# A change to a kernel

A Trainium2 kernel in raw Bass. Each change is traced through the code before it is run; then its result is given, and at the end why.

## The inputs

The reference program's inputs, by name, type and shape:

~~~text
x: float32 [4, 512, 512]
ctx_1024: float32 [4, 512, 256]
g_xattn: float32 [2]
g_ffn: float32 [2]
L0_xattn_in_proj_w: float32 [512, 256]
L0_xattn_conv_w: float32 [512, 4]
L0_xattn_conv_b: float32 [512]
L0_xattn_x_proj_w: float32 [48, 512]
L0_xattn_dt_proj_w: float32 [512, 16]
L0_xattn_dt_proj_b: float32 [512]
L0_xattn_A_log: float32 [512, 16]
L0_xattn_D: float32 [512]
L0_ffn_gate_weight: float32 [16, 512]
L0_ffn_expert_bias: float32 [16]
L0_ffn_gate_proj: float32 [16, 256, 512]
L0_ffn_up_proj: float32 [16, 256, 512]
L0_ffn_down_proj: float32 [16, 512, 256]
L0_ffn_shared_gate: float32 [256, 512]
L0_ffn_shared_up: float32 [256, 512]
L0_ffn_shared_down: float32 [512, 256]
L1_xattn_in_proj_w: float32 [512, 256]
L1_xattn_conv_w: float32 [512, 1, 4]
L1_xattn_conv_b: float32 [512]
L1_xattn_x_proj_w: float32 [48, 512]
L1_xattn_dt_proj_w: float32 [512, 16]
L1_xattn_dt_proj_b: float32 [512]
L1_xattn_A_log: float32 [512, 16]
L1_xattn_D: float32 [512]
L1_ffn_base_w: float32 [512, 512]
L1_ffn_base_b: float32 [512]
L1_ffn_router_w: float32 [8, 512]
L1_ffn_router_b: float32 [8]
L1_ffn_lora_A: float32 [8, 512, 16]
L1_ffn_lora_B: float32 [8, 16, 512]
~~~

## The kernel

This version passes the check below. Parts that the changes do not touch are left out, as marked.

~~~python
from contextlib import ExitStack
import concourse.bass as bass
from concourse import mybir
F32 = mybir.dt.float32
I32 = mybir.dt.int32
U32 = mybir.dt.uint32
ALU = mybir.AluOpType
ACT = mybir.ActivationFunctionType
AX = mybir.AxisListType
P = 128
NB, L, D = 4, 512, 512
DM, NS, DR, DC = 256, 16, 16, 4
ET, QT, KC = D // P, L // P, DM // P
NT = NB * QT
NE, TOPK, NGRP, GKEEP, SCALING = 16, 4, 4, 2, 2.5
GSZ = NE // NGRP
INNER = 256
IT = INNER // P
TILE = 256
RT = TILE // P
CHUNKS = (NB * L * TOPK + NE * (P - 1)) // P
FULL, HALF = 32, 15
NTILE = FULL + HALF
WGU = ET * INNER
WPK = 2 * WGU + IT * D
# ... lines 26 to 29 left out
C_CB, C_DB, C_D, C_A = DC, DC + 1, DC + 2, DC + 3
STAGES = 2 * NB
HS = 2 * NS
# ... lines 33 to 36 left out
TPS = -(-NTILE // (STAGES - FIRST_B))
KINDS = [j % 3 == 1 and j > 1 for j in range(NTILE)]
assert sum(KINDS) == HALF and CHUNKS <= RT * FULL + HALF and HALF >= NE - 1
BLOCKS = [1 if k else RT for k in KINDS]
DONE = [sum(BLOCKS[:j]) for j in range(NTILE + 1)]
NCH = RT * FULL + HALF
PAIRS = TOPK * NT
# ... lines 44 to 49 stand in the diff
    with ExitStack() as ctx:
        def sb(name, shape, dt=F32):
            return ctx.enter_context(nc.sbuf_tensor(name, shape, dt))
        def sem(name):
            return ctx.enter_context(nc.semaphore(name))
        X = sb("x_res", [P, NT, D])
        Y = sb("y_scan", [P, NB, ET, L])
        DEL = sb("delta", [P, 2, ET, L])
        DU = sb("du", [P, 2, ET, L])
        DA = sb("decay", [P, 2, 2, L])
        W = sb("state", [P, 4, 2, L])
        BC = sb("bc_rows", [P, 4, 2, L])
        SW = sb("softplus_tmp", [P, ET, L])
        ZS = sb("z_gate", [P, QT, D])
        YSB = sb("expert_out", [P, RT, D])
        HB = sb("hidden", [P, 2, 2 * TILE])
        MW = sb("expert_w", [P, 2, WPK])
        CTX = sb("ctx_t", [P, KC, L])
        INW = sb("in_w", [P, KC, D])
        XPW = sb("xproj_w", [P, 2, ET, DR + 2 * NS])
        DTW = sb("dt_w", [DR + 2 * NS, D])
        CH = sb("chan", [P, 2, ET, CHC])
        AN = sb("neg_a", [P, 2, ET, NS])
        XDBL = sb("x_dbl", [DR + 2 * NS, L])
        ID = sb("ident", [P, P])
        US = sb("upper", [P, P])
        ON = sb("ones", [P, P])
        TRI = sb("tri", [P, NE, NE])
        GW = sb("router_w", [P, ET, NE])
        EB = sb("expert_bias", [P, NE])
        TG = sb("tanh_gates", [P, 4])
        RB = sb("router1_b", [P, E1])
        MV = sb("mean_var", [P, QT, 2])
        RS = sb("rstd", [P, QT])
        NBI = sb("neg_mean_rstd", [P, QT])
        SC = sb("scores", [P, QT, NE])
        RK = sb("rank", [P, NT, NE])
# ... lines 87 to 94 stand in the diff
            return ap.rearrange("p a b -> p (a b)")
        ST = SM[:, 7, 0:QT * 6].rearrange("p (q s) -> p q s", s=6)
        XN, XNT = Y[:, 2], Y[:, 3]
        T1, T2 = flat(ZS[:, 0:2]), flat(ZS[:, 2:4])
        IDX = SEL[:, :, :].rearrange("p t e -> p (t e)")[:, 0:NCH].bitcast(I32)
        FREE = MW[:, 1, 4 * L:]
# ... lines 101 to 114 stand in the diff
        BB = SW[:, 0, :]
        DAS = [DA[:, 0], DA[:, 1]] + [
            MW[:, 1, a * 2 * L:(a + 1) * 2 * L].rearrange("p (m n) -> p m n", m=2) for a in range(2)]
        XN1, XNT1 = [DEL[:, 0], DEL[:, 1]], [DU[:, 0], DU[:, 1]]
        MID, MIDT = BC[:, 0, 0:1].rearrange("p a (q n) -> p (a q) n", q=QT), BC[:, 1, 0]
# ... lines 120 to 133 stand in the diff
        ld_x = [sem(f"ld_x{b}") for b in range(NB)]
        ld_inw, ld_dtw, ld_ffn1 = sem("ld_inw"), sem("ld_dtw"), sem("ld_ffn1")
        ctx_in, bc_stored = sem("ctx_in"), sem("bc_stored")
        bc_in = [sem(f"bc_in{u}") for u in range(BODY)]
# ... lines 138 to 145 stand in the diff
        e_ready, w1_ready, corr_ready, ln_ready = sem("e_ready"), sem("w1_ready"), sem("corr_ready"), sem("ln_ready")
        relu_added, bias_ready, bias_added = sem("relu_added"), sem("bias_ready"), sem("bias_added")
        delta_ready, seed_ready, du_ready = sem("delta_ready"), sem("seed_ready"), sem("du_ready")
        da_ready, mulb_done, scan_done = sem("da_ready"), sem("mulb_done"), sem("scan_done")
        mulc_done, w_free, y_half, y4_ready = sem("mulc_done"), sem("w_free"), sem("y_half"), sem("y4_ready")
        var_ready, std_step, std_ready, zn_ready, zs_ready = sem("var_ready"), sem("std_step"), sem("std_ready"), sem("zn_ready"), sem("zs_ready")
        yg_done, yt_done, xacc = sem("yg_done"), sem("yt_done"), sem("xacc")
        xn_ready, xnt_done, xnt_ready = sem("xn_ready"), sem("xnt_done"), sem("xnt_ready")
        router_done, sc_ready, ranked = sem("router_done"), sem("sc_ready"), sem("ranked")
        counted, counts_read, slots_ready = sem("counted"), sem("counts_read"), sem("slots_ready")
        split_ready, placed, rowhot, chunkhot = sem("split_ready"), sem("placed"), sem("rowhot"), sem("chunkhot")
        indexed, index_ready = sem("indexed"), sem("index_ready")
        shgu_done, shsil_ready, shh_ready, shdown_done, shacc = (
            sem("shgu_done"), sem("shsil_ready"), sem("shh_ready"), sem("shdown_done"), sem("shacc"))
# ... lines 160 to 166 stand in the diff
            return PS[:, et] if s == 0 else PRE[et % 2]
        def dt_bank(s, et):
            return (PRE[0], AUX[0])[et % 2] if s == FIRST_B else pre_bank(s, et)
        def rows_of(j):
            if j % 2 == 0:
                return ZS[:, 0:RT]
            return Y[:, 3, 0:RT] if j < SWAP else CTX[:, :, :]
        def chunk_of(j):
            halves = sum(KINDS[:j])
            return RT * FULL + halves if KINDS[j] else RT * (j - halves)
        def expert_at(j):
            return chunk_of(j) - RT * FULL + FULL if KINDS[j] else chunk_of(j) // RT
        def out_bank(j, r):
            return PS[:, 2 + (DONE[j] + r) % 2]
        def rows_in(j):
            return 16 * sum(BLOCKS[i] for i in range(j % 2, j + 1, 2))
# ... lines 183 to 188 left out
        def place(s, i, c):
# ... lines 190 to 203 left out
        def _(sp):
# ... lines 205 to 222 left out
            def load_unit(s, k):
                sp.wait_ge(mulc_done, HS * s + k + 1 - BODY + PRE_MULC)
                load_rows(s, k % NS, k % BODY)
            def load_pair(s, i, u):
                if s == FIRST_B and i == 0:
                    sp.wait_ge(mulc_done, HS * s + u + 1 - BODY + PRE_MULC)
                else:
                    sp.wait_ge(mulc_done, HS * s + i * HPT + 2 * u + PRE_MULC - HPT + 2)
                load_rows(s, i * BODY + u, u)
            def load_tile_w(j, slot):
                if j >= 2:
                    sp.wait_ge(y_done, DONE[j - 1])
                at = expert_at(j)
# ... lines 236 to 245 stand in the diff
            for layer in range(2):
                sp.dma_start(CH[:, layer], t[f"chan{layer}"].rearrange("(e p) n -> p e n", p=P)).then_inc(ld_chan, 16)
                sp.dma_start(XPW[:, layer], t[f"xprojT{layer}"].rearrange("(e p) n -> p e n", p=P)).then_inc(ld_proj, 16)
            sp.dma_start(TG[:, :], t["gates"][0, :].partition_broadcast(P)).then_inc(ld_small, 16)
            sp.dma_start(GW[:, :, :], t["gwT"].rearrange("(k p) n -> p k n", p=P)).then_inc(ld_small, 16)
            sp.dma_start(EB[:, :], t["ebias"][0, :].partition_broadcast(P)).then_inc(ld_small, 16)
            sp.dma_start(RB[:, :], t["rb"][0, :].partition_broadcast(P)).then_inc(ld_small, 16)
# ... lines 253 to 258 stand in the diff
                    load_layer_dt(1)
                sp.wait_ge(bc_stored, 16 * (s + 1))
                for k in range(HS):
                    load_unit(s, k)
                    if k == HPT + 1:
                        load_ctx(s + 2)
                        if s == NB - 2:
                            load_layer_in(1)
# ... lines 267 to 272 stand in the diff
                if k == HPT + 1:
                    load_ctx(NB + 2)
# ... lines 275 to 282 stand in the diff
                for u in range(BODY):
                    m = TPS * (s - FIRST_B) + i * BODY + u
                    if u == 0:
# ... lines 286 to 288 left out
                    elif s + 1 < STAGES:
                        if u == 1:
                            sp.wait_ge(bc_stored, 16 * (s + 2))
                        load_pair(s + 1, 0, u - 1)
                    if m == 0:
                        sp.wait_ge(scan_done, HS * FIRST_B + PRE_SCAN)
# ... lines 295 to 302 stand in the diff
            for s in range(FIRST_B, STAGES):
                for i in range(TURNS):
                    if i == TURNS - 1 and s + 2 < STAGES:
                        load_ctx(s + 2)
                    tile_turn(s, i)
            sp.wait_ge(y_done, DONE[NTILE])
            for i in range(2):
                sp.wait_ge(tw_in[i], 16 * ((NTILE - i) // 2))
# ... lines 311 to 316 stand in the diff
                sp.wait_ge(x_final, QT * (b + 1))
                sp.dma_start(out_t[b], X[:, b * QT:(b + 1) * QT, :]).then_inc(out_stored, 16)
            for q in range(QT):
                sp.wait_ge(x_final, QT * (NB - 1) + q + 1)
                sp.dma_start(out_t[NB - 1][:, q, :], X[:, (NB - 1) * QT + q, :]).then_inc(out_stored, 16)
            sp.wait_ge(out_stored, 16 * (NB - 1 + QT))
        @block.gpsimd
        def _(pool):
# ... lines 325 to 335 left out
            def mul_c(s, i, c):
# ... lines 337 to 342 left out
                nc.gpsimd.tensor_tensor(W[:, c % 4], W[:, c % 4], bcast2(BC[:, u, 1, :]), ALU.mult).then_inc(mulc_done, 1)
# ... lines 344 to 349 left out
            def step_relu(s, h):
# ... lines 351 to 353 left out
                nc.gpsimd.tensor_tensor(sw, sw, two(Y[:, yslot(s)], h), ALU.add).then_inc(relu_added, 1)
# ... lines 355 to 369 left out
            def gather_rows(j):
                if j >= 2:
                    pool.wait_ge(xt_done, 2 * (j - 1))
                if j == SWAP + 1:
                    pool.wait_ge(inproj_done, ET * STAGES)
                for r in range(BLOCKS[j]):
                    at = chunk_of(j) + r
# ... lines 377 to 386 stand in the diff
                    if i == 3 and c == 6:
                        pool.wait_ge(shgu_done, IT * NB)
                        gather_rows(1)
            for s in range(FIRST_B, STAGES):
                for i in range(TURNS):
# ... lines 392 to 399 stand in the diff
                                step_corr(s + 1, c % 2)
                            if n == 13:
                                step_relu(s + 1, c % 2)
                            if n == 14:
                                step_sum(s + 1, c % 2)
            def add_bias(b):
                pool.wait_ge(bias_ready, 1)
# ... lines 407 to 425 stand in the diff
                for et in (2 * pair, 2 * pair + 1):
                    conv_tap_one(s, et)
            def conv_tap_one(s, et):
                if s >= 2:
                    act.wait_ge(scan_done, HS * (s - 1) + PRE_SCAN)
                act.wait_ge(inproj_done, ET * s + et + 1)
                nc.scalar.activation(DU[:, s % 2, et, :], pre_bank(s, et), ACT.Identity, bias=CH[:, lay(s), et, C_CB:C_CB + 1],
                                     scale=CH[:, lay(s), et, DC - 1:DC]).then_inc(tap_first, 1)
            def conv_silu(s):
                act.wait_ge(conv_step, 3 * ET * (s + 1))
                nc.scalar.activation(flat(DU[:, s % 2]), flat(DU[:, s % 2]), ACT.Silu).then_inc(u_ready, ET)
# ... lines 437 to 439 left out
            def x_dbl(s):
# ... lines 441 to 444 left out
                nc.scalar.activation(XDBL[:, :], PRE[0][0:DR + 2 * NS, :], ACT.Copy).then_inc(xdbl_ready, 1)
# ... lines 446 to 450 left out
            def step_abs_one(s, et):
                if 2 <= s < NB + 2:
                    act.wait_ge(yt_done, QT * (s - 1))
                elif s == NB + 2:
                    act.wait_ge(indexed, ROUNDS)
# ... lines 456 to 460 left out
                nc.scalar.activation(Y[:, yslot(s), et, :], dt_bank(s, et), ACT.Relu, bias=bias).then_inc(dt_read, 1)
            def step_exp(s):
                act.wait_ge(dt_read, ET * (s + 1))
                dl, sw = flat(DEL[:, s % 2]), flat(SW[:, :, :])
                nc.scalar.activation(dl, dl, ACT.Exp, scale=-1.0).then_inc(e_ready, 2)
# ... lines 466 to 471 left out
            def step_log(s):
                act.wait_ge(corr_ready, 2 * (s + 1))
                nc.scalar.activation(flat(DEL[:, s % 2]), flat(DEL[:, s % 2]), ACT.Ln, bias=1.0).then_inc(ln_ready, 2)
            def two(t, h):
                return flat(t[:, 2 * h:2 * h + 2])
            def exp_half(s, h):
                act.wait_ge(dt_read, ET * s + 2 * (h + 1))
                nc.scalar.activation(two(DEL[:, s % 2], h), two(DEL[:, s % 2], h), ACT.Exp, scale=-1.0).then_inc(e_ready, 1)
# ... lines 480 to 492 left out
            def seed_half(s, h):
                act.wait_ge(relu_added, 2 * (s + 1))
                act.wait_ge(u_ready, ET * (s + 1))
                for et in (2 * h, 2 * h + 1):
                    ins = nc.scalar.activation(Y[:, yslot(s), et, :], DU[:, s % 2, et, :], ACT.Identity,
                                               scale=CH[:, lay(s), et, C_D:C_D + 1])
                ins.then_inc(seed_ready, 1)
            def z_gate(f):
                act.wait_ge(zn_ready, 2 * f + 1)
                b = f % NB
                for q in range(QT):
                    ins = nc.scalar.activation(ZS[:, q, :], X[:, b * QT + q, :], ACT.Silu, bias=NBI[:, q:q + 1],
                                               scale=RS[:, q:q + 1])
                ins.then_inc(zs_ready, 1)
            def norm(f, xn):
# ... lines 508 to 510 left out
                for q in range(QT):
                    nc.scalar.activation(xn[:, q, :], X[:, (f % NB) * QT + q, :], ACT.Identity, bias=NBI[:, q:q + 1],
                                         scale=RS[:, q:q + 1]).then_inc(xn_ready, 1)
# ... lines 514 to 519 left out
            def rstd_exp(v):
                act.wait_ge(std_step, v + 1)
                nc.scalar.activation(RS[:, :], RS[:, :], ACT.Exp, scale=-0.5).then_inc(std_ready, 1)
            def decay(s, i, c):
                n = da_slots(s, i)
                state, half, _ = place(s, i, c)
                act.wait_ge(scan_done, i * HPT + (HS * s + c + 1 + PRE_SCAN - n))
                for m in range(2):
                    et = 2 * half + m
                    ins = nc.scalar.activation(DAS[c % n][:, m, 1:], DEL[:, s % 2, et, 1:], ACT.Exp,
                                               scale=AN[:, lay(s), et, state:state + 1])
                ins.then_inc(da_ready, 1)
            def keep_half(s):
                act.wait_ge(w_free, HS * s + NS + PRE_W)
                nc.scalar.activation(flat(Y[:, yslot(s), 0:2]), flat(PS[:, 0:2]), ACT.Copy).then_inc(y_half, 1)
            def mark_rows(n):
                act.wait_ge(split_ready, 1)
                if n >= 3:
                    act.wait_ge(indexed, n - 2)
                act.wait_ge(xn_stored, 16 * NB)
                hot = ROWHOT[n % 3]
                for c in range(PPR):
                    at = c % TOPK * NT + PPR // TOPK * n + c // TOPK
                    ins = nc.scalar.activation(hot[:, c, :], COUNT1, ACT.Abs, bias=NROW1[:, at:at + 1])
                ins.then_inc(placed, 1)
                act.wait_ge(placed, n + 1)
                for a in range(PPR // TOPK):
                    g = PPR // TOPK * n + a
                    own = flat(hot[:, TOPK * a:TOPK * a + TOPK, :])
                    ins = nc.scalar.activation(own, own, ACT.Relu, bias=ROWID[:, g:g + 1], scale=NROWID[:, g:g + 1])
                ins.then_inc(rowhot, 1)
            def norm_t(f, xnt, ks):
                for k in ks:
# ... lines 553 to 555 left out
                    nc.scalar.activation(xnt[:, k, :], AUX[k % 2], ACT.Copy).then_inc(xnt_ready, 1)
            def route_exp(f):
                act.wait_ge(router_done, f + 1)
                nc.scalar.activation(SC[:, :, :], AUX[0][:, 0:QT * NE].rearrange("p (q e) -> p q e", e=NE), ACT.Exp,
                                     scale=-1.0).then_inc(sc_ready, 1)
            def shared_tanh(b, it):
# ... lines 562 to 564 left out
                nc.scalar.activation(HB[:, it, :], AUX[0], ACT.Tanh, scale=0.5).then_inc(shsil_ready, 1)
            def tile_rows(j, h):
# ... lines 567 to 569 left out
                n = P * BLOCKS[j]
                nc.scalar.activation(XST[:, 2 * h:2 * h + 2, 0:n], XT[:, h, :, 0:n], ACT.Copy).then_inc(xst_ready, 1)
            def tile_tanh(j, it):
                act.wait_ge(gu_done, j * 2 + it + 1)
                if j >= 2:
                    act.wait_ge(y_done, DONE[j - 1])
# ... lines 576 to 586 stand in the diff
            nc.scalar.activation(TG[:, 2:3], TG[:, 2:3], ACT.Copy, scale=0.5).then_inc(tg_ready, 1)
            act.wait_ge(ld_chan, 32)
            for layer in range(2):
                nc.scalar.activation(AN[:, layer], CH[:, layer, :, C_A:C_A + NS], ACT.Exp).then_inc(a_ready, 1)
            act.wait_ge(a_ready, 2)
            nc.scalar.activation(AN[:, :, :, :], AN[:, :, :, :], ACT.Copy, scale=-1.0).then_inc(a_ready, 1)
# ... lines 593 to 675 left out
            step_exp(p)
            for c in range(4, HPT):
                decay(s, 3, c)
# ... lines 679 to 684 stand in the diff
                p = s + 1
                for u in range(BODY):
                    n = i * BODY + u
# ... lines 688 to 738 left out
            nc.scalar.activation(BB, BB, ACT.Copy, scale=TG[:, 3:4]).then_inc(bias_ready, 1)
            for b in range(NB + 1):
# ... lines 741 to 743 left out
                if l >= 0:
                    act.wait_ge(shift_ready, l + 1)
                    nc.scalar.activation(SM[:, 1, 0:QT * E1], SM[:, 0, 0:QT * E1], ACT.Exp).then_inc(exp_ready, 1)
# ... lines 747 to 758 left out
        def _(pe):
            def in_proj(s, pair):
# ... lines 761 to 764 left out
                for et in (2 * pair, 2 * pair + 1):
                    if pair and s:
                        pe.wait_ge(conv_step, 3 * ET * s + 4 + et - 1)
                    for k in range(KC):
                        mm = nc.tensor.matmul(pre_bank(s, et), INW[:, k, et * P:(et + 1) * P], CTX[:, k, :],
                                              start=(k == 0), stop=(k == KC - 1))
                    mm.then_inc(inproj_done, 1)
            def in_one(s, et):
# ... lines 773 to 776 left out
                for k in range(KC):
                    mm = nc.tensor.matmul(pre_bank(s, et), INW[:, k, et * P:(et + 1) * P], CTX[:, k, :],
# ... lines 779 to 782 left out
            def x_some(s, ets):
                pe.wait_ge(ld_proj, 32)
                for et in ets:
                    pe.wait_ge(u_ready, ET * s + et + 1)
                    mm = nc.tensor.matmul(PRE[0][0:DR + 2 * NS, :], XPW[:, lay(s), et, :], DU[:, s % 2, et, :],
# ... lines 788 to 809 left out
            def sum_state(s, i, c):
                if i == 2 and c == 0:
                    sum_skip(s, 1)
                pe.wait_ge(mulc_done, i * HPT + (HS * s + c + 1 + PRE_MULC))
                for m in range(2):
                    mm = nc.tensor.matmul(PS[:, m], ID[:, :], W[:, c % 4, m, :],
                                          start=False, stop=True, skip_group_check=True)
                mm.then_inc(w_free, 1)
            def y_transposes(f, y, lts):
                pe.wait_ge(yg_done, f + 1)
                for lt in lts:
                    if lt >= 2:
                        pe.wait_ge(xacc, QT * f + lt - 1)
                    for et in range(ET):
                        mm = nc.tensor.transpose(AUX[lt % 2][:, et * P:(et + 1) * P], y[:, et, lt * P:(lt + 1) * P], ID[:, :])
                    mm.then_inc(yt_done, 1)
            def norm_transposes(f, xn, ks):
                pe.wait_ge(xn_ready, QT * (f + 1))
                for k in ks:
                    if k >= 2:
                        pe.wait_ge(xnt_ready, ET * f + k - 1)
                    for q in range(QT):
                        mm = nc.tensor.transpose(AUX[k % 2][:, q * P:(q + 1) * P], xn[:, q, k * P:(k + 1) * P], ID[:, :])
                    mm.then_inc(xnt_done, 1)
            def route(f):
                pe.wait_ge(xnt_ready, ET * (f + 1))
                for q in range(QT):
                    for k in range(ET):
                        mm = nc.tensor.matmul(AUX[0][:, q * NE:(q + 1) * NE], XNT[:, k, q * P:(q + 1) * P], GW[:, k, :],
                                              start=(k == 0), stop=(k == ET - 1))
                mm.then_inc(router_done, 1)
            def shared_in(b, it):
# ... lines 842 to 846 left out
                for g in range(2):
                    for k in range(ET):
                        at = g * WGU + k * INNER + it * P
                        mm = nc.tensor.matmul(AUX[g], MW[:, 0, at:at + P], XNT[:, k, :], start=(k == 0), stop=(k == ET - 1))
                mm.then_inc(shgu_done, 1)
            def shared_out(b, qs):
                pe.wait_ge(shh_ready, IT * (b + 1))
                for q in qs:
                    for it in range(IT):
                        at = 2 * WGU + it * D
                        mm = nc.tensor.matmul(AUX[q % 2], HB[:, it, q * P:(q + 1) * P], MW[:, 0, at:at + D],
                                              start=(it == 0), stop=(it == IT - 1))
                    mm.then_inc(shdown_done, 1)
            def tile_transposes(j, h):
# ... lines 861 to 863 left out
                for k in range(2):
                    for r in range(BLOCKS[j]):
                        at = (2 * h + k) * P
                        mm = nc.tensor.transpose(XT[:, h, k, r * P:(r + 1) * P], rows_of(j)[:, r, at:at + P], ID[:, :])
                mm.then_inc(xt_done, 1)
            def index_round(n):
# ... lines 870 to 876 stand in the diff
                u, n = j, P * BLOCKS[j]
                pe.wait_ge(tw_in[u % 2], 16 * (j // 2 + 1))
                pe.wait_ge(xst_ready, 2 * j + 2)
                for it in range(IT):
                    pe.wait_ge(h_ready, j * 2 + (it - 1 + PRE_H))
                    for g in range(2):
                        for k in range(ET):
                            at = g * WGU + k * INNER + it * P
                            mm = nc.tensor.matmul(PS[:, it, g * TILE:g * TILE + n], MW[:, u % 2, at:at + P],
                                                  XST[:, k, 0:n], start=(k == 0), stop=(k == ET - 1))
                    mm.then_inc(gu_done, 1)
            def tile_out(j, it):
                u = j
                pe.wait_ge(h_ready, j * 2 + (it + 1 + PRE_H))
                for r in range(BLOCKS[j]):
                    if it == 0 and DONE[j] + r >= 2:
                        pe.wait_ge(yev, DONE[j] + r - 1)
                    at = 2 * WGU + it * D
                    mm = nc.tensor.matmul(out_bank(j, r), HT[:, u % 2, it, r * P:(r + 1) * P], MW[:, u % 2, at:at + D],
                                          start=(it == 0), stop=(it == IT - 1))
                    if it == IT - 1:
                        mm.then_inc(y_done, 1)
            pe.sem_inc(w_free, PRE_W)
# ... lines 900 to 906 left out
            for s in range(FIRST_B):
# ... lines 908 to 913 left out
                for c in range(HPT):
                    sum_state(s, 0, c)
                    if c == 1 and f >= 0:
                        if g >= 0:
                            pe.wait_ge(shacc, QT * g + 2)
# ... lines 919 to 934 left out
                for c in range(HPT):
                    sum_state(s, TURNS - 1, c)
                    if c == 1 and f >= 0:
                        if g >= 0:
                            pe.wait_ge(shacc, QT * (g + 1))
# ... lines 940 to 1051 left out
        def _(dve):
            steps = [0]
            def link(ins):
                steps[0] += 1
                ins.then_inc(dve_step, 1)
                dve.wait_ge(dve_step, steps[0])
# ... lines 1058 to 1104 left out
            def stats(b):
                for q in range(QT):
                    ins = nc.vector.bn_stats(ST[:, q, :], X[:, b * QT + q, :])
                link(ins)
                for q in range(QT):
                    ins = nc.vector.bn_aggr(MV[:, q, :], ST[:, q, :])
# ... lines 1111 to 1121 left out
            def scan_add(f, lts, gate):
                for lt in lts:
                    dve.wait_ge(yt_done, QT * f + lt + 1)
                    xr = X[:, (f % NB) * QT + lt, :]
# ... lines 1126 to 1131 left out
            def rank_of(out, m, n, tri, s1=T1, s2=T2):
# ... lines 1133 to 1135 left out
                own = m.unsqueeze(3).to_broadcast([P, QT, n, n])
# ... lines 1137 to 1141 left out
            def route(b):
# ... lines 1143 to 1180 left out
                nc.vector.tensor_tensor(cw, cw, tot.unsqueeze(2).to_broadcast([P, QT, NE]), ALU.mult).then_inc(ranked, 1)
            def slots():
# ... lines 1183 to 1186 left out
                count, rows = SM[:, 6, 0:NTILE], SM[:, 5, 0:NE]
# ... lines 1188 to 1224 left out
                over_t = lambda v: v.unsqueeze(1).to_broadcast([P, NT, NE])
                link(nc.vector.tensor_tensor(ex, ci, ct, ALU.subtract))
                slot = T2[:, 0:n2].rearrange("p (t e) -> p t e", e=NE)
                away = T2[:, n2:2 * n2].rearrange("p (t e) -> p t e", e=NE)
# ... lines 1229 to 1234 left out
                slk = SM[:, 1:1 + TOPK, 0:NT]
                parts = [T1[:, k * n2:(k + 1) * n2].rearrange("p (t e) -> p t e", e=NE) for k in range(TOPK)]
                def of_rank(out, v):
                    for k in range(TOPK):
                        ins = nc.vector.scalar_tensor_tensor(out=parts[k], in0=RK[:, :, :], scalar=float(k), in1=v,
                                                             op0=ALU.is_equal, op1=ALU.mult)
                    link(ins)
                    for k in range(TOPK):
# ... lines 1243 to 1249 stand in the diff
                link(nc.vector.scalar_tensor_tensor(out=at(NROW1), in0=at(CHUNK1), scalar=float(P), in1=slk, op0=ALU.mult,
                                                    op1=ALU.subtract))
                nc.vector.tensor_scalar(CHUNK1, CHUNK1, 1.0, None, ALU.add)
                link(nc.vector.tensor_scalar(NROW1, NROW1, -1.0, None, ALU.add))
                ends = T1[:, 0:(NTILE) * NE].rearrange("p (j e) -> p j e", e=NE)
                nc.vector.tensor_tensor(ends[:, 0:FULL, :], upto.unsqueeze(1).to_broadcast([P, FULL, NE]),
                                        count[:, 0:FULL].unsqueeze(2).to_broadcast([P, FULL, NE]), ALU.is_lt)
                link(nc.vector.tensor_tensor(ends[:, FULL:, :], upto2.unsqueeze(1).to_broadcast([P, HALF, NE]),
                                             count[:, 0:HALF].unsqueeze(2).to_broadcast([P, HALF, NE]), ALU.is_lt))
# ... lines 1259 to 1276 stand in the diff
                dve.wait_ge(bc_in[u], 16 * row_loads(s, i, c))
                dve.wait_ge(scan_done, HS * s + i * HPT + c + PRE_SCAN)
                nc.vector.tensor_tensor(drive(s), DU[:, s % 2, 2 * h:2 * h + 2, :], bcast2(BC[:, u, 0, :]),
                                        ALU.mult).then_inc(mulb_done, 1)
            def scan(s, i, c):
                k = HS * s + i * HPT + c
                dve.wait_ge(mulb_done, k + 1)
                dve.wait_ge(da_ready, k + 1)
                dve.wait_ge(w_free, k + PRE_W - 3)
                nc.vector.tensor_tensor_scan(flat(W[:, c % 4]), flat(DAS[c % da_slots(s, i)]), flat(drive(s)), 0.0, ALU.mult,
# ... lines 1287 to 1290 left out
            def add_y(s, k):
                dve.wait_ge(mulc_done, HS * s + k + 1 + PRE_MULC)
                dve.wait_ge(w_free, HS * s + k - 1 + PRE_W)
                y = Y[:, yslot(s), 2 * (k % 2):2 * (k % 2) + 2, :]
                nc.vector.tensor_tensor(y, y, W[:, k % 4], ALU.add).then_inc(w_free, 1)
# ... lines 1296 to 1309 left out
            def shared_add(b, qs):
                for q in qs:
                    dve.wait_ge(shdown_done, QT * b + q + 1)
                    xr = X[:, b * QT + q, :]
                    nc.vector.scalar_tensor_tensor(out=xr, in0=AUX[q % 2], scalar=TG[:, 2:3], in1=xr, op0=ALU.mult,
                                                   op1=ALU.add).then_inc(shacc, 1)
# ... lines 1316 to 1318 left out
                nc.vector.memset(da, 0.0).then_inc(zeroed, 1)
            nc.vector.memset(NEG1[:, :], -1.0).then_inc(zeroed, 1)
            dve.wait_ge(masks, 6)
# ... lines 1322 to 1328 stand in the diff
            for pair in range(2):
                conv(0, pair)
            step_round(0)
# ... lines 1332 to 1335 left out
            for s in range(FIRST_B):
                f, p, g = s - 1, s + 1, s - 2
                for c in range(HPT):
# ... lines 1339 to 1341 left out
                    if c == 3:
                        if f >= 0:
                            dve.wait_ge(w_free, HS * s + PRE_W)
# ... lines 1345 to 1387 left out
            slots()
# ... lines 1389 to 1395 left out
                    shared_add(f, (2, 3))
            for c in range(HPT):
                unit(s, 3, c)
# ... lines 1399 to 1406 stand in the diff
            delta_u(p, 0)
            def tile_turn(s, i, prep):
                for u in range(BODY):
                    j = TPS * (s - FIRST_B) + i * BODY + u - 1
                    for h in range(2):
# ... lines 1412 to 1416 left out
                        elif s > FIRST_B:
                            add_y(s - 1, HS - 2 + c)
# ... lines 1419 to 1429 left out
            dve.wait_ge(w_free, HS * FIRST_B + PRE_W)
            for s in range(FIRST_B, STAGES):
                for i in range(TURNS):
# ... lines 1433 to 1450 stand in the diff
                dve.wait_ge(mid_done, b + 1)
                for h in range(2):
                    ins = nc.vector.tensor_tensor(v8(0)[:, 2 * h:2 * h + 2, :], MIDL[h][:, :, E1 * RANK1:],
                                                  RB[:, :].unsqueeze(1).to_broadcast([P, 2, E1]), ALU.add)
                link(ins)
                m = SM[:, 2, 0:QT]
                link(nc.vector.reduce_max(m, v8(0), AX.X))
                nc.vector.tensor_tensor(v8(0), v8(0), over_e(m), ALU.subtract).then_inc(shift_ready, 1)
            def lora_gates(b):
                m = SM[:, 2, 0:QT]
                dve.wait_ge(exp_ready, b + 1)
                link(nc.vector.reduce_sum(m, v8(1), AX.X))
                link(nc.vector.reciprocal(m, m))
                link(nc.vector.tensor_tensor(v8(1), v8(1), over_e(m), ALU.mult))
                rank_of(v8(3), v8(1), E1, TRI[:, 0:E1, 0:E1], flat(SW[:, 1:2]), flat(SW[:, 2:3]))
                link(nc.vector.tensor_scalar(v8(3), v8(3), 2.0, None, ALU.is_lt))
                link(nc.vector.tensor_tensor(v8(3), v8(3), v8(1), ALU.mult))
                link(nc.vector.reduce_sum(m, v8(3), AX.X))
                link(nc.vector.reciprocal(m, m))
# ... lines 1470 to 1474 left out
                for h in range(2):
                    gates = v8(3)[:, 2 * h:2 * h + 2, :].unsqueeze(3).to_broadcast([P, 2, E1, RANK1])
                    ins = nc.vector.tensor_tensor(by_expert(MID[:, 2 * h:2 * h + 2, :]),
                                                  by_expert(MIDL[h][:, :, 0:E1 * RANK1]), gates, ALU.mult)
                ins.then_inc(midg_ready, 1)
            def lora_add(b):
                dve.wait_ge(bias_added, b + 1)
                for q in range(QT):
                    dve.wait_ge(ffn_done, QT * b + q + 1)
                    xr = X[:, b * QT + q, :]
                    nc.vector.scalar_tensor_tensor(out=xr, in0=PS[:, q], scalar=TG[:, 3:4], in1=xr, op0=ALU.mult,
                                                   op1=ALU.add).then_inc(x_final, 1)
# ... lines 1487 to 1493 stand in the diff
                    lora_logits(l)
                if b < NB:
# ... lines 1496 to 1498 left out
                if b < NB:
                    scan_gate(f, Y[:, b], flat(Y[:, b]))
# ... lines 1501 to 1506 left out
def _layouts(a):
# ... lines 1508 to 1520 left out
    def packed(gate, up, down):
        n = gate.shape[0]
        rows = [w.transpose(0, 2, 1).reshape(n, ET, P, INNER).transpose(0, 2, 1, 3).reshape(n, P, WGU) for w in (gate, up)]
        rows.append(down.transpose(0, 2, 1).reshape(n, IT, P, D).transpose(0, 2, 1, 3).reshape(n, P, IT * D))
        return np.concatenate(rows, axis=2)
# ... lines 1526 to 1549 left out
~~~

## The check

Each version is built for the chip and then run in the instruction-level simulator with its race detector on. The run must end, and the outputs must be finite and agree with the reference within bounds. A version can fail by a data race, a semaphore race, a deadlock, NaN or inf, wrong values, a read of memory that it has not written, or a refusal by the build. The simulator fills memory that was never written with NaN and refuses most reads of bytes that still belong to an earlier tile.

## Change 1, to the kernel above

~~~diff
--- before.py
+++ after.py
@@ -44,6 +44,7 @@
 PPR = 8
 ROUNDS = PAIRS // PPR
 SWAP = 24
+SPARE = 2 * P
 BIG = 3.0e38
 PRE_SCAN, PRE_MULC, PRE_W, PRE_H = 4, 8, 4, 2
 def build(nc, t):
@@ -87,8 +88,8 @@
         CW = sb("route_w", [P, NT, NE])
         SEL = sb("selected", [P, NT, NE])
         SM = sb("small", [P, 8, QT * NE])
-        SLU = sb("slots", [P, TOPK, NT], U32)
-        CWK = sb("slot_w", [P, TOPK, NT])
+        SLOTW = sb("slot_w", [P, NCH])
+        PLACE = sb("place", [P, RT])
         TE = sb("tile_expert", [P, NTILE], I32)
         NEG1 = sb("minus_one", [P, 1])
         def flat(ap):
@@ -101,14 +102,14 @@
         COUNT1 = FREE[:, 0:P]
         ROWID, NROWID, NROW1 = FREE[:, P:P + NT], FREE[:, P + NT:P + 2 * NT], FREE[:, P + 2 * NT:P + 2 * NT + PAIRS]
         CHUNK1 = SM[:, 5, 0:PAIRS]
+        CWK, SHARE = SM[:, 1:1 + TOPK, 0:NT], FREE[:, 2 * P - 32:2 * P - 32 + PAIRS]
         ROWHOT = [v.rearrange("p (c r) -> p c r", r=P) for v in (flat(XN[:, 0:2]), flat(XN[:, 2:4]), T1)]
-        CHUNKHOT = [v.rearrange("p (t k j) -> p t k j", k=TOPK, j=NCH) for v in (
-            flat(YSB[:, :, :])[:, 0:PPR * NCH], T2[:, 0:PPR * NCH], FREE[:, 2 * L - PPR * NCH:2 * L])]
+        HOTS = [flat(Y[:, 3])[:, i * TOPK * 2 * NCH:(i + 1) * TOPK * 2 * NCH] for i in range(3)] + [
+            flat(YSB[:, :, :])[:, 0:TOPK * 2 * NCH], T2[:, 0:TOPK * 2 * NCH], FREE[:, 2 * L - TOPK * 2 * NCH:2 * L]]
+        CHUNKHOT = [v.rearrange("p (k a j) -> p k a j", k=TOPK, a=2) for v in HOTS]
         XST = flat(ZS[:, RT:QT]).rearrange("p (k r) -> p k r", k=ET)
         HT = HB[:, :, :].rearrange("p s (i r) -> p s i r", i=IT)
-        GK = [W[:, 0:2].rearrange("p a b n -> p (a b) n"), W[:, 2:4].rearrange("p a b n -> p (a b) n"),
-              DA[:, :, :, :].rearrange("p a b n -> p (a b) n"),
-              MW[:, 1, 0:QT * D].rearrange("p (q n) -> p q n", q=QT)]
+        OUT = [YSB, X[:, 0:RT]]
         BW = MW[:, 0, 0:ET * D].rearrange("p (k n) -> p k n", k=ET)
         LA = MW[:, 0, ET * D:ET * D + ET * MR].rearrange("p (k n) -> p k n", k=ET)
         LB = MW[:, 1, QT * D:QT * D + D]
@@ -120,14 +121,13 @@
         PS = ctx.enter_context(nc.psum_tensor("banks", [P, 8, 512], F32))
         PRE = [PS[:, 4], PS[:, 5]]
         AUX = [PS[:, 6], PS[:, 7]]
-        INDEX = PRE[1][:, 0:NCH]
+        INDEX = PRE[1][:, 0:2 * NCH]
         MIDL = [bank[:, 0:2 * MR].rearrange("p (q m) -> p q m", m=MR) for bank in (PRE[0], AUX[0])]
         XT = PS[:, 0:2].rearrange("p a (k r) -> p a k r", k=ET // 2)
         bc_d = nc.dram_tensor("bc_d", (STAGES, 2 * NS, L), F32, kind="Internal").ap()
-        xn_d = nc.dram_tensor("xn_d", (NB * L, D), F32, kind="Internal").ap()
-        ys_d = nc.dram_tensor("ys_d", (NCH * P, D), F32, kind="Internal").ap()
-        ys_c = ys_d.rearrange("(c p) n -> p c n", p=P)
-        xn_t = xn_d.rearrange("(b q p) n -> b p q n", p=P, q=QT)
+        xn_d = nc.dram_tensor("xn_d", (SPARE + NB * L, D), F32, kind="Internal").ap()
+        acc_d = nc.dram_tensor("acc_d", (SPARE + NB * L, D), F32, kind="Internal").ap()
+        xn_t, acc_t = [v[SPARE:, :].rearrange("(b q p) n -> b p q n", p=P, q=QT) for v in (xn_d, acc_d)]
         x_t = t["x"].rearrange("b (q p) n -> b p q n", p=P)
         out_t = t["out"].rearrange("b (q p) n -> b p q n", p=P)
         ld_chan, ld_proj, ld_small, ld_shared = sem("ld_chan"), sem("ld_proj"), sem("ld_small"), sem("ld_shared")
@@ -138,8 +138,9 @@
         xn_stored = sem("xn_stored")
         xs_in = [sem(f"xs_in{i}") for i in range(2)]
         tw_in = [sem(f"tw_in{i}") for i in range(2)]
-        ys_stored, out_stored = sem("ys_stored"), sem("out_stored")
-        gathered = [sem(f"gathered{q}") for q in range(QT)]
+        added, out_stored = sem("added"), sem("out_stored")
+        spare_stored, acc_stored = sem("spare_stored"), sem("acc_stored")
+        acc_in = [sem(f"acc_in{q}") for q in range(QT)]
         masks, zeroed, a_ready, tg_ready, counts = sem("masks"), sem("zeroed"), sem("a_ready"), sem("tg_ready"), sem("counts")
         inproj_done, tap_first, conv_step, u_ready = sem("inproj_done"), sem("tap_first"), sem("conv_step"), sem("u_ready")
         xproj_done, xdbl_ready, dt_done, dt_read = sem("xproj_done"), sem("xdbl_ready"), sem("dt_done"), sem("dt_read")
@@ -160,7 +161,7 @@
         xt_done, xst_ready, gu_done, sil_ready, h_ready = (
             sem("xt_done"), sem("xst_ready"), sem("gu_done"), sem("sil_ready"), sem("h_ready"))
         hg_ready, y_done, yev, dve_step = sem("hg_ready"), sem("y_done"), sem("yev"), sem("dve_step")
-        combined, exp_ready, shift_ready = sem("combined"), sem("exp_ready"), sem("shift_ready")
+        exp_ready, shift_ready = sem("exp_ready"), sem("shift_ready")
         mid_done, midg_ready, midt_done, midt_ready, ffn_done, x_final = (
             sem("mid_done"), sem("midg_ready"), sem("midt_done"), sem("midt_ready"), sem("ffn_done"), sem("x_final"))
         def pre_bank(s, et):
@@ -236,10 +237,9 @@
                 e = sp.value_load(TE[0:1, at:at + 1], min_val=0, max_val=NE - 1)
                 sp.dma_start(MW[:, slot, :], t["moe_w"][bass.ds(e, 1), :, :].rearrange("a p n -> p (a n)")
                              ).then_inc(tw_in[slot], 16)
-            def store_tile(j):
-                sp.wait_ge(yev, DONE[j + 1])
-                at, n = chunk_of(j), BLOCKS[j]
-                sp.dma_start(ys_c[:, at:at + n, :], YSB[:, 0:n, :]).then_inc(ys_stored, 16)
+            def store_sum(b):
+                sp.wait_ge(shacc, QT * (b + 1))
+                sp.dma_start(acc_t[b], X[:, b * QT:(b + 1) * QT, :]).then_inc(acc_stored, 16)
             load_layer_in(0)
             load_ctx(0)
             load_layer_dt(0)
@@ -253,6 +253,8 @@
             for b in range(NB):
                 sp.dma_start(X[:, b * QT:(b + 1) * QT, :], x_t[b]).then_inc(ld_x[b], 16)
             sp.dma_start(MW[:, 0, :], t["moe_w"][NE]).then_inc(ld_shared, 16)
+            for rows in (xn_d, acc_d):
+                sp.dma_start(rows[0:SPARE, :], t["x"][0, 0:SPARE, :]).then_inc(spare_stored, 16)
             load_ctx(1)
             for s in range(NB):
                 if s == NB - 1:
@@ -267,6 +269,8 @@
                 if s:
                     sp.wait_ge(xn_ready, QT * s)
                     sp.dma_start(xn_t[s - 1], XN).then_inc(xn_stored, 16)
+                if s >= 2:
+                    store_sum(s - 2)
             sp.wait_ge(bc_stored, 16 * FIRST_B)
             for k in range(HS):
                 load_unit(NB, k)
@@ -275,8 +279,10 @@
                 if k == 2 * HPT - 1:
                     sp.wait_ge(xn_ready, QT * NB)
                     sp.dma_start(xn_t[NB - 1], XN).then_inc(xn_stored, 16)
+                    store_sum(NB - 2)
                 if k == HS - 4:
-                    sp.wait_ge(slots_ready, 2)
+                    store_sum(NB - 1)
+                    sp.wait_ge(slots_ready, 1)
                     sp.wait_ge(shdown_done, QT * NB)
                     load_tile_w(0, 0)
             def tile_turn(s, i):
@@ -295,8 +301,6 @@
                         sp.wait_ge(indexed, ROUNDS)
                     if m + 1 < NTILE:
                         load_tile_w(m + 1, (m + 1) % 2)
-                    if m:
-                        store_tile(m - 1)
             sp.wait_ge(bc_stored, 16 * (FIRST_B + 1))
             for u in range(BODY - 1):
                 load_pair(FIRST_B, 0, u)
@@ -311,6 +315,10 @@
             sp.dma_start(BW, t["base_wT"].rearrange("(k p) n -> p k n", p=P)).then_inc(ld_ffn1, 16)
             sp.dma_start(LA, t["loraA"].rearrange("(k p) n -> p k n", p=P)).then_inc(ld_ffn1, 16)
             sp.dma_start(LB, t["loraB"]).then_inc(ld_ffn1, 16)
+            sp.wait_ge(added, 16 * NCH)
+            for b in range(NB):
+                for q in range(QT):
+                    sp.dma_start(X[:, b * QT + q, :], acc_t[b][:, q, :]).then_inc(acc_in[q], 16)
             sp.wait_ge(du_ready, 2 * STAGES)
             sp.dma_start(BB, t["base_b"][0, :].partition_broadcast(P)).then_inc(ld_ffn1, 16)
             for b in range(NB - 1):
@@ -377,10 +385,20 @@
                     nc.gpsimd.indirect_dma_start(
                         out=rows_of(j)[:, r, :], out_offset=None, in_=xn_d,
                         in_offset=bass.IndirectOffsetOnAxis(ap=IDX[:, at:at + 1], axis=0)).then_inc(xs_in[j % 2], 16)
+            def add_rows(j):
+                pool.wait_ge(yev, DONE[j + 1])
+                if j:
+                    pool.wait_ge(added, 16 * DONE[j])
+                for r in range(BLOCKS[j]):
+                    at = chunk_of(j) + r
+                    nc.gpsimd.indirect_dma_start(
+                        out=acc_d, out_offset=bass.IndirectOffsetOnAxis(ap=IDX[:, at:at + 1], axis=0),
+                        in_=OUT[j % 2][:, r, :], in_offset=None, compute_op=ALU.add).then_inc(added, 16)
             for i in range(TURNS):
                 for c in range(HPT):
                     mul_c(NB, i, c)
                     if i == 3 and c == 4:
+                        pool.wait_ge(spare_stored, 32)
                         pool.wait_ge(xn_stored, 16 * NB)
                         pool.wait_ge(index_ready, 1)
                         gather_rows(0)
@@ -392,8 +410,12 @@
                     for c in range(HPT):
                         mul_c(s, i, c)
                         m = TPS * (s - FIRST_B) + i * BODY + c // 2
+                        if m == 0 and c == 0:
+                            pool.wait_ge(acc_stored, 16 * NB)
                         if c % 2 == 0 and m + 2 < NTILE:
                             gather_rows(m + 2)
+                        if c % 2 and m >= 2:
+                            add_rows(m - 2)
                         n = i * BODY + c // 2
                         if s + 1 < STAGES:
                             if n == 12:
@@ -407,19 +429,9 @@
                 pool.wait_ge(xn_ready, QT * (NB + b + 1))
                 xr = X[:, b * QT:(b + 1) * QT, :]
                 nc.gpsimd.tensor_tensor(xr, xr, BB.unsqueeze(1).to_broadcast([P, QT, D]), ALU.add).then_inc(bias_added, 1)
-            pool.wait_ge(w_free, HS * STAGES + PRE_W)
-            pool.wait_ge(ys_stored, 16 * NTILE)
-            for g in range(NT):
-                b, q = g // QT, g % QT
-                if b:
-                    pool.wait_ge(combined, TOPK * QT * (b - 1) + (TOPK - 1) * QT + q + 1)
-                for k in range(TOPK):
-                    nc.gpsimd.indirect_dma_start(
-                        out=GK[q][:, k, :], out_offset=None, in_=ys_d,
-                        in_offset=bass.IndirectOffsetOnAxis(ap=SLU[:, k, g:g + 1], axis=0)).then_inc(gathered[q], 16)
-                if q == QT - 1 and b:
-                    add_bias(b - 1)
-            add_bias(NB - 1)
+            add_rows(NTILE - 1)
+            for b in range(NB):
+                add_bias(b)
         @block.scalar
         def _(act):
             def conv_tap(s, pair):
@@ -576,11 +588,13 @@
                 n = P * BLOCKS[j]
                 nc.scalar.activation(HT[:, j % 2, it, 0:n], PS[:, it, 0:n], ACT.Tanh, scale=0.5).then_inc(sil_ready, 1)
             def tile_out(j):
-                if j:
-                    act.wait_ge(ys_stored, j * 16)
+                if j >= 2:
+                    act.wait_ge(added, 16 * DONE[j - 1])
                 for r in range(BLOCKS[j]):
                     act.wait_ge(y_done, DONE[j] + r + 1)
-                    nc.scalar.activation(YSB[:, r, :], out_bank(j, r), ACT.Copy).then_inc(yev, 1)
+                    at = chunk_of(j) + r
+                    nc.scalar.activation(OUT[j % 2][:, r, :], out_bank(j, r), ACT.Copy, scale=SLOTW[:, at:at + 1]
+                                         ).then_inc(yev, 1)
             act.wait_ge(ld_small, 16 * 4)
             nc.scalar.activation(TG[:, :], TG[:, :], ACT.Tanh).then_inc(tg_ready, 1)
             act.wait_ge(tg_ready, 1)
@@ -679,6 +693,8 @@
                 if c == 6:
                     step_log(p)
             seed(p)
+            act.wait_ge(acc_stored, 16)
+            act.wait_ge(index_ready, 1)
             act.wait_ge(w_free, HS * FIRST_B + PRE_W)
             nc.scalar.activation(flat(Y[:, 0, 2:4]), flat(PS[:, 0:2]), ACT.Copy).then_inc(y4_ready, 1)
             def tile_turn(s, i, prep):
@@ -870,7 +886,7 @@
                 pe.wait_ge(rowhot, n + 1)
                 pe.wait_ge(chunkhot, n + 1)
                 for c in range(PPR):
-                    mm = nc.tensor.matmul(INDEX, ROWHOT[n % 3][:, c, :], CHUNKHOT[n % 3][:, c // TOPK, c % TOPK, :],
+                    mm = nc.tensor.matmul(INDEX, ROWHOT[n % 3][:, c, :], flat(CHUNKHOT[2 * (n % 3) + c // TOPK][:, c % TOPK]),
                                           start=(n == 0 and c == 0), stop=(n == ROUNDS - 1 and c == PPR - 1))
                 mm.then_inc(indexed, 1)
             def tile_in(j):
@@ -1243,7 +1259,6 @@
                         ins = nc.vector.reduce_sum(out[:, k, :], parts[k], AX.X)
                     link(ins)
                 of_rank(slk, slot)
-                nc.vector.tensor_copy(SLU[:, :, :], slk).then_inc(slots_ready, 1)
                 at = lambda v: v.rearrange("p (k t) -> p k t", k=TOPK)
                 link(nc.vector.tensor_scalar(at(NROW1), slk, 1.0 / P, -0.5 + 0.5 / P, ALU.mult, ALU.add))
                 link(nc.vector.tensor_scalar(CHUNK1, NROW1, float(1 << 23), -float(1 << 23), ALU.add, ALU.add))
@@ -1259,18 +1274,35 @@
                 num = SM[:, 7, 0:NTILE]
                 link(nc.vector.reduce_sum(num, ends, AX.X))
                 nc.vector.tensor_scalar(TE[:, :], num, float(NE - 1), None, ALU.min).then_inc(slots_ready, 1)
-                dve.wait_ge(slots_ready, 2)
+                dve.wait_ge(slots_ready, 1)
+                share = SHARE.rearrange("p (k t) -> p k t", k=TOPK)
+                own = SM[:, 0, 0:NT]
+                nc.vector.reciprocal(own, ROWID)
                 of_rank(CWK, CW[:, :, :])
+                link(nc.vector.tensor_tensor(share, CWK, own.unsqueeze(1).to_broadcast([P, TOPK, NT]), ALU.mult))
                 dve.sem_inc(split_ready, 1)
             def mark_chunks(n):
                 if n >= 3:
                     dve.wait_ge(indexed, n - 2)
-                g = PPR // TOPK * n
-                own = CHUNK1.rearrange("p (k t) -> p t k", k=TOPK)[:, g:g + PPR // TOPK, :]
-                row = COUNT1[:, 0:NCH].unsqueeze(1).unsqueeze(1)
-                shape = [P, PPR // TOPK, TOPK, NCH]
-                nc.vector.tensor_tensor(CHUNKHOT[n % 3], row.to_broadcast(shape), own.unsqueeze(3).to_broadcast(shape),
-                                        ALU.is_equal).then_inc(chunkhot, 1)
+                row = COUNT1[:, 0:NCH].unsqueeze(1).to_broadcast([P, TOPK, NCH])
+                over_j = lambda v: v.unsqueeze(2).to_broadcast([P, TOPK, NCH])
+                of_group = lambda v, g: v.rearrange("p (k t) -> p t k", k=TOPK)[:, g, :]
+                for a in range(PPR // TOPK):
+                    hot, g = CHUNKHOT[2 * (n % 3) + a], PPR // TOPK * n + a
+                    ins = nc.vector.tensor_tensor(hot[:, :, 0, :], row, over_j(of_group(CHUNK1, g)), ALU.is_equal)
+                link(ins)
+                for a in range(PPR // TOPK):
+                    hot, g = CHUNKHOT[2 * (n % 3) + a], PPR // TOPK * n + a
+                    ins = nc.vector.tensor_tensor(hot[:, :, 1, :], hot[:, :, 0, :], over_j(of_group(SHARE, g)), ALU.mult)
+                ins.then_inc(chunkhot, 1)
+            def read_index():
+                dve.wait_ge(indexed, ROUNDS)
+                nc.vector.tensor_copy(SLOTW[:, :], INDEX[:, NCH:])
+                empty = T2[:, 0:NCH]
+                for r in range(RT):
+                    ins = nc.vector.tensor_scalar(empty[:, r::RT], INDEX[:, r:NCH:RT], 0.0, PLACE[:, r:r + 1], ALU.is_equal, ALU.mult)
+                link(ins)
+                nc.vector.tensor_tensor(IDX, empty, INDEX[:, 0:NCH], ALU.add).then_inc(index_ready, 1)
             def mul_b(s, i, c):
                 _, h, u = place(s, i, c)
                 dve.wait_ge(du_ready, 2 * s + h + 1)
@@ -1322,7 +1354,9 @@
             link(nc.vector.tensor_tensor_scan(COUNT1, ON[:, :], ON[:, :], 0.0, ALU.mult, ALU.add))
             link(nc.vector.tensor_tensor(T1[:, 0:P], ID[:, :], COUNT1, ALU.mult))
             link(nc.vector.reduce_sum(SM[:, 0, 0:1], T1[:, 0:P], AX.X))
-            link(nc.vector.tensor_scalar(SM[:, 0, 1:2], SM[:, 0, 0:1], -float(P + 1), None, ALU.add))
+            link(nc.vector.tensor_scalar(SM[:, 0, 1:2], SM[:, 0, 0:1], float(SPARE - P - 1), None, ALU.add))
+            for r in range(RT):
+                link(nc.vector.tensor_scalar(PLACE[:, r:r + 1], SM[:, 0, 0:1], float(r * P - 1), None, ALU.add))
             link(nc.vector.tensor_scalar(ROWID, COUNT1[:, 0:NT], float(P), SM[:, 0, 1:2], ALU.mult, ALU.add))
             link(nc.vector.tensor_scalar(NROWID, ROWID, -1.0, None, ALU.mult))
             dve.wait_ge(ld_chan, 32)
@@ -1399,8 +1433,7 @@
                 if c == 2:
                     step_round(p)
                 if c == 3:
-                    dve.wait_ge(indexed, ROUNDS)
-                    nc.vector.tensor_copy(IDX, INDEX).then_inc(index_ready, 1)
+                    read_index()
                     step_relu(p)
                 if c == 6:
                     step_sum(p)
@@ -1433,18 +1466,6 @@
                     tile_turn(s, i, s + 1 < STAGES)
             add_y(s, HS - 2)
             add_y(s, HS - 1)
-            def combine(b):
-                steps_kq = [(k, q) for q in range(QT) for k in range(TOPK)] if b == 0 else [
-                    (k, q) for k in range(TOPK) for q in range(QT)]
-                for n, (k, q) in enumerate(steps_kq):
-                    if k:
-                        dve.wait_ge(combined, TOPK * QT * b + n - (QT if b else 1) + 1)
-                    else:
-                        dve.wait_ge(gathered[q], 16 * TOPK * (b + 1))
-                    xr, g = X[:, b * QT + q, :], b * QT + q
-                    nc.vector.scalar_tensor_tensor(out=xr, in0=GK[q][:, k, :], scalar=CWK[:, k, g:g + 1], in1=xr,
-                                                   op0=ALU.mult, op1=ALU.add).then_inc(combined, 1)
-                dve.wait_ge(combined, TOPK * QT * (b + 1))
             v8 = lambda i: SM[:, i, 0:QT * E1].rearrange("p (q e) -> p q e", e=E1)
             over_e = lambda v: v.unsqueeze(2).to_broadcast([P, QT, E1])
             def lora_logits(b):
@@ -1487,7 +1508,8 @@
             for b in range(NB + 1):
                 f, l = NB + b, b - 1
                 if b < NB:
-                    combine(b)
+                    for q in range(QT):
+                        dve.wait_ge(acc_in[q], 16 * (b + 1))
                     dve.wait_ge(xn_ready, QT * f)
                     stats(b)
                 if l >= 0:
~~~

### Trace

1. Hunks in order.
- Constants: `SPARE = 2 * P`.
- SBUF: `SLU`, `CWK` go; `SLOTW` [P, NCH] and `PLACE` [P, RT] come.
- Views: `CWK` in `SM`, `SHARE` in `FREE`, six `HOTS`, `OUT = [YSB, X[:, 0:RT]]`; `GK` goes.
- PSUM and DRAM: `INDEX` doubles; `xn_d` gains 256 spare rows; `acc_d` comes, with 256 spare rows too; `ys_d` goes.
- Semaphores: `added`, `spare_stored`, `acc_stored`, `acc_in[q]` replace `ys_stored`, `gathered`, `combined`.
- SP: `store_sum`, spare-row fills, reload of `X` from `acc_t`; `store_tile` goes; `slots_ready` target 1.
- Pool: `add_rows` scatter-adds; the gather/combine loop goes.
- ACT: `tile_out` scales by `SLOTW`, writes `OUT[j % 2]`; two waits before `y4_ready`.
- PE: `index_round` streams two planes.
- DVE: share computation, two-plane `mark_chunks`, `read_index`, `PLACE`; `combine` goes.

2. Sizes. NCH = 2*32+15 = 79, so `INDEX` is 158 fp32 columns, inside one 512-column bank. One hot block is 4*2*79 = 632 elements. Three in `Y[:, 3]` take 1896 of 2048; YSB and T2 hold 1024 each. `FREE` is 3072-2048 = 1024 wide, and its hot block is 392:1024. `NROW1` ends at 128+32+64 = 224, and `SHARE` is 224:288. No overlap. SBUF bytes: 512 removed, 316+8 added, so space does not grow.

3. Are the index values right? `SM[:, 0, 0:1]` is p+1. The new constant is 256-128-1 = 127, so ROWID = 128(t+1)+p+128 = 256+128t+p, which is SPARE plus the token row. It is never zero, so the reciprocal is finite. The second plane sums ROWID * (weight/ROWID) = weight. `PLACE[r]` = p+1+128r-1 = p+128r, within 0..255. For r=0 the strided slices have 40 columns, for r=1 39, on both sides. Empty slots get index p+128r and weight 0. Values close.

4. Can one tile's two scatters repeat a destination? The skill's DMA page warns that an accumulating DMA loses writes on a repeated index or beside another access of the same bytes. Full tile k covers chunks 2k and 2k+1 of one expert: a token occurs once per expert, and spare rows differ by r. Between tiles, `pool.wait_ge(added, 16 * DONE[j])` stands before the issue. That closes duplicates and cross-tile overlap.

5. OUT reuse. Tile 2 on ACT writes YSB after `added` >= 16*DONE[1], which is tile 0's adds (tile 0 has two blocks: 32). Tile 1's adds cannot raise the count early, because `add_rows(1)` itself waits for 32. Tile 46 waits for DONE[45], and the adds of 45 need that count too. This semaphore is exact. Turn m adds m-2: m runs 0..47, so 0..45 are added in the loop, then `add_rows(NTILE - 1)` adds 46. The total 16*79 meets SP's `16 * NCH`.

6. `read_index` operands. SLOTW is copied from PSUM; `empty` lies in T2 and is finished through `link`; the final add has one PSUM input, which VectorE permits. `index_ready` comes after the link, so SLOTW is complete before ACT's `act.wait_ge(index_ready, 1)`. T2 was HOTS[4], and `indexed` >= 8 has released it. CWK overwrites slk only after its last linked reader. `own` is ahead of of_rank's links in DVE order.

7. HOTS[0..2] lie in `Y[:, 3]`, which is XNT, read by `shared_in(3, it)`. Does `mark_chunks(0)` wait for `shgu_done`? It has no such wait in the printed lines. An earlier DVE wait on `shsil_ready` could give it, but the placement is left out, so this remains open. Likewise `store_sum(NB - 2)` at k=15 needs shacc 12; the place of that shared_add is left out.

8. Initial values of acc_d. `store_sum(b)` waits shacc 4(b+1) and writes 4 row groups. Spare rows are filled, and Pool waits `spare_stored` >= 32, the total of both. Pool waits `acc_stored` >= 64 at m=0, c=0, also the total. Scatter starts at m=2. Those are exact.

9. ACT's `act.wait_ge(acc_stored, 16)` has to mean that the store of X's batch 0 has read its source, since tile 1 writes X[:, 0:2]. The increments: store_sum(0) at s=2, store_sum(1) at s=3, then 2 and 3. Between them SP waits only shacc, xn_ready and row loads; nothing on SP waits `acc_stored`. Unless other waits order them, all four may be in flight on one semaphore. Four completions of +16 arrive in pieces of +1 per engine. Could 16 be reached as 15 from store 0 and 1 from store 1? The skill's DMA page states that completion is not FIFO per issuing engine and that two in-flight DMAs sharing a semaphore let a partial count pass. No wait on `acc_stored` closes this. In time the stores are a stage apart, but that is not an order.

10. The reload has the same form with no distance at all:
`for b ...: for q ...: sp.dma_start(X[:, b*QT+q, :], acc_t[b][:, q, :]).then_inc(acc_in[q], 16)`.
For q=0 SP issues b=0,1,2,3 without a wait among them. DVE waits `acc_in[0]` >= 16 for b=0. Counts: b=0 may give 12 and b=1 give 4, and the wait passes while part of X[:, 0] is stale. For b=1, 32 may be met with pieces of b=2 and b=3. Only b=3's target of 64 is the full total. Does anything else order them? `xn_ready >= QT*f` concerns ACT's previous norm, not these loads. The removed path gated the b+1 gathers on `combined`, so each old target was exact; that gate went with it. `ld_x` uses one semaphore per b for the same shape of load.

11. Remaining: final stores wait `x_final`. `add_bias` waits xn_ready(NB+b) and bias_ready, so its X write follows the reads. Reload of X[:, 0:2] follows all `added`, so OUT[1] is drained.

12. Weighing. Index algebra, legality and scatter ordering hold. The waits on `acc_in[q]` >= 16(b+1), and perhaps the one on `acc_stored` >= 16, can be met by different DMAs' increments on every schedule, since nothing seen orders those DMAs. The XNT overlap and the SP stall depend on unseen lines and rank below. The forecast is a semaphore race reported at these partial waits.

Verdict before the run: it fails with a semaphore race (chance of passing: 14 in 100).

### Result

The version failed with a semaphore race.

~~~text
SemaphoreRace: DVE (I-12160) waits for semaphore $126 acc_in0 >= 16, which can be met by SP (I-1242) (incremented it to 16) and also by SP (I-1250) (incremented it to 48): on hardware the wait may pass after either.
~~~

## Trying a fix

Step 10 found this: DVE's `acc_in0 >= 16` admits I-1242's 16 or I-1250's increment, which reached 48. One semaphore per batch, awaited at its total of 64, makes each wait exact. Step 9's `acc_stored` wait on ACT perhaps has the same slip and needs all four stores.

~~~diff
--- before.py
+++ after.py
@@ -141,5 +141,5 @@
         added, out_stored = sem("added"), sem("out_stored")
         spare_stored, acc_stored = sem("spare_stored"), sem("acc_stored")
-        acc_in = [sem(f"acc_in{q}") for q in range(QT)]
+        acc_in = [sem(f"acc_in{b}") for b in range(NB)]
         masks, zeroed, a_ready, tg_ready, counts = sem("masks"), sem("zeroed"), sem("a_ready"), sem("tg_ready"), sem("counts")
         inproj_done, tap_first, conv_step, u_ready = sem("inproj_done"), sem("tap_first"), sem("conv_step"), sem("u_ready")
@@ -319,5 +319,5 @@
             for b in range(NB):
                 for q in range(QT):
-                    sp.dma_start(X[:, b * QT + q, :], acc_t[b][:, q, :]).then_inc(acc_in[q], 16)
+                    sp.dma_start(X[:, b * QT + q, :], acc_t[b][:, q, :]).then_inc(acc_in[b], 16)
             sp.wait_ge(du_ready, 2 * STAGES)
             sp.dma_start(BB, t["base_b"][0, :].partition_broadcast(P)).then_inc(ld_ffn1, 16)
@@ -694,5 +694,5 @@
                     step_log(p)
             seed(p)
-            act.wait_ge(acc_stored, 16)
+            act.wait_ge(acc_stored, 16 * NB)
             act.wait_ge(index_ready, 1)
             act.wait_ge(w_free, HS * FIRST_B + PRE_W)
@@ -1509,6 +1509,5 @@
                 f, l = NB + b, b - 1
                 if b < NB:
-                    for q in range(QT):
-                        dve.wait_ge(acc_in[q], 16 * (b + 1))
+                    dve.wait_ge(acc_in[b], 16 * QT)
                     dve.wait_ge(xn_ready, QT * f)
                     stats(b)
~~~

Each `acc_in[b]` receives exactly four increments of 16 and is awaited at 64, and `acc_stored` is awaited only at its total, so no other increment can meet either wait. The semaphore count stays the same. ACT now waits for `store_sum(NB - 1)`, which SP issues after `shacc` reaches 16; that likely depends on nothing ACT does later, so a deadlock is improbable. The overlap left open in step 7 could still hide a data race. Chance of passing: 84 in 100.

The patched version passed the check.

The run confirms the cure in the simulator; the patched version was not run on a chip. The `acc_in` part gives up nothing, since DVE already waited for all four rows of a batch. The ACT hunk was not tested alone: no message named `acc_stored`, so "has the same slip" was not shown by a run, and "needs all four stores" is false. Of the four stores only `store_sum(0)` reads `X[:, 0:RT]`, so a semaphore of its own would do, and overlap with the later stores is given up. The deadlock forecast guessed at left-out lines.

## Why change 1 failed

The Trainium skill's DMA page gives the rule: a DMA's 16 arrives as separate increments, and DMAs in flight together finish in no fixed order. Before the change, `pool.wait_ge(combined, ...)` held back the gathers of each later batch. A chip could be harmed too: `stats(b)` could read stale rows, as that page reports of a shared semaphore. This kernel was not run on one.

The trace in hindsight. The forecast was right. Step 10 decided it, on the semaphore that the message names.

Step 9 is false in "SP waits only shacc, xn_ready and row loads": each stage also has `sp.wait_ge(bc_stored, 16 * (s + 1))`. Its "the stores are a stage apart" is false too: `store_sum(NB - 2)` and `store_sum(NB - 1)` are both issued in stage `NB`, at `k == 2 * HPT - 1` and `k == HS - 4`.

Step 12 overreaches in "on every schedule". For b = 3 the `acc_in[q]` target is the full total, as step 10 says. For `acc_stored` no run reported a race, and the patched version changed that wait together with the others. Whether unprinted waits order the stores, or a chip could be harmed there, stays open.

Step 7's two doubts rested on left-out lines. The patched version leaves those lines alone and passes, so the check finds no fault there.

To carry over. When a gated sequence of DMAs becomes an ungated loop, check each semaphore that takes several DMAs: a wait for less than the total in flight on it identifies none of them. Give each such DMA its own semaphore, wait for the full total, or order the later DMAs after the wait or after the increments that it counts.
